# Reordering of the last phase (third norm, FFN, output) across the tensor, scalar and vector streams, with the third-norm channel sum moved from GpSimd to the vector engine

A Trainium2 kernel in raw Bass, reviewed for correctness before it was run.

## The reference

~~~python
import numpy as np
import jax
import jax.numpy as jnp
def _softmax(x, axis=-1):
    return jax.nn.softmax(x, axis=axis)
def _gelu(x):
    return jax.nn.gelu(x, approximate=True)
def _silu(x):
    return jax.nn.silu(x)
def _sigmoid(x):
    return jax.nn.sigmoid(x)
def _layernorm(x, axis=-1, eps=1e-05):
    m = jnp.mean(x, axis=axis, keepdims=True)
    v = jnp.var(x, axis=axis, keepdims=True)
    return (x - m) / jnp.sqrt(v + eps)
def _scatter_add(tgt, idx, src, axis=0):
    return tgt.at[idx].add(src)
def _segment_sum(src, seg, n):
    return jax.ops.segment_sum(src, seg, n)
kernel_name = 'mk_vit_tower_d1_tok_img1024_r4_432049'
def setup_inputs(seed: int=0):
    np.random.seed(seed)
    _w = jnp.asarray
    def _rec_inputs():
        import jax
        import jax.numpy as jnp
        _rk = jax.random.key(seed)
        x = -0.000125008 + 0.999885 * jax.random.normal(jax.random.fold_in(_rk, 1), (4, 512, 256, 4), jnp.float32)
        return x
    x = _rec_inputs()
    def _L0_tok_setup():
        import jax, jax.numpy as jnp
        import numpy as np
        key = jax.random.key(seed)
        k1, k2, k3 = jax.random.split(key, 3)
        B, H, I, O, Dp1 = (4, 512, 256, 256, 4)
        x = jax.random.normal(k1, (B, H, I, Dp1), dtype=jnp.float32)
        weight = 0.1 * jax.random.normal(k2, (O, Dp1), dtype=jnp.float32)
        weighted_sum = 0.1 * jax.random.normal(k3, (O, I), dtype=jnp.float32)
        return {'x': x, 'weight': weight, 'weighted_sum': weighted_sum}
    _L0_tok_all = _L0_tok_setup()
    _L0_tok_in = {k: v for k, v in _L0_tok_all.items() if k in ('weight', 'weighted_sum')}
    del _L0_tok_all
    def _L0_attn_setup():
        import jax, jax.numpy as jnp
        import numpy as np
        DIM = 256
        HEADS = 16
        HIDDEN = 512
        EPS = 1e-06
        def _rmsnorm(x, scale):
            norm = jnp.linalg.norm(x, axis=-1, keepdims=True)
            return x * (scale * (x.shape[-1] ** 0.5 + EPS) / norm)
        key = jax.random.key(seed)
        ks = jax.random.split(key, 8)
        B, N, C = (4, 1024, DIM)
        s = 0.02
        return {'x': jax.random.normal(ks[0], (B, N, C), dtype=jnp.float32), 'scale1': jnp.ones((C,), jnp.float32), 'scale2': jnp.ones((C,), jnp.float32), 'gamma': jnp.ones((C,), jnp.float32), 'qkv_w': jax.random.normal(ks[1], (3 * C, C), jnp.float32) * s, 'proj_w': jax.random.normal(ks[2], (C, C), jnp.float32) * s, 'proj_b': jnp.zeros((C,), jnp.float32), 'conv1_w': jax.random.normal(ks[3], (HIDDEN, C), jnp.float32) * s, 'conv1_b': jnp.zeros((HIDDEN,), jnp.float32), 'conv2_w': jax.random.normal(ks[4], (C, HIDDEN), jnp.float32) * s, 'conv2_b': jnp.zeros((C,), jnp.float32)}
    _L0_attn_all = _L0_attn_setup()
    _L0_attn_in = {k: v for k, v in _L0_attn_all.items() if k in ('scale1', 'scale2', 'gamma', 'qkv_w', 'proj_w', 'proj_b', 'conv1_w', 'conv1_b', 'conv2_w', 'conv2_b')}
    del _L0_attn_all
    def _L0_ffn_setup():
        import jax, jax.numpy as jnp
        import numpy as np
        B, N, D = (4, 512, 256)
        SPARSITY = 0.01
        key = jax.random.key(seed)
        k1, k2, k3 = jax.random.split(key, 3)
        x = jax.random.normal(k1, (B, N, D), dtype=jnp.float32)
        spatial = jax.random.normal(k2, (D, D), dtype=jnp.float32) * 0.02
        freq = jnp.fft.fft(spatial, axis=-1)
        k = int(D * SPARSITY)
        mag = jnp.abs(freq)
        kth = jax.lax.top_k(mag, k)[0][:, -1:]
        w_sparse = jnp.where(mag >= kth, freq, 0.0 + 0j)
        bias = jax.random.normal(k3, (D,), dtype=jnp.float32) * 0.01
        return {'x': x, 'w_freq_real': jnp.real(w_sparse).astype(jnp.float32), 'w_freq_imag': jnp.imag(w_sparse).astype(jnp.float32), 'bias': bias}
    _L0_ffn_all = _L0_ffn_setup()
    _L0_ffn_in = {k: v for k, v in _L0_ffn_all.items() if k in ('w_freq_real', 'w_freq_imag', 'bias')}
    del _L0_ffn_all
    return {'x': x, 'L0_tok_weight': _L0_tok_in['weight'], 'L0_tok_weighted_sum': _L0_tok_in['weighted_sum'], 'L0_attn_scale1': _L0_attn_in['scale1'], 'L0_attn_scale2': _L0_attn_in['scale2'], 'L0_attn_gamma': _L0_attn_in['gamma'], 'L0_attn_qkv_w': _L0_attn_in['qkv_w'], 'L0_attn_proj_w': _L0_attn_in['proj_w'], 'L0_attn_proj_b': _L0_attn_in['proj_b'], 'L0_attn_conv1_w': _L0_attn_in['conv1_w'], 'L0_attn_conv1_b': _L0_attn_in['conv1_b'], 'L0_attn_conv2_w': _L0_attn_in['conv2_w'], 'L0_attn_conv2_b': _L0_attn_in['conv2_b'], 'L0_ffn_w_freq_real': _L0_ffn_in['w_freq_real'], 'L0_ffn_w_freq_imag': _L0_ffn_in['w_freq_imag'], 'L0_ffn_bias': _L0_ffn_in['bias']}
def reference(x, L0_tok_weight, L0_tok_weighted_sum, L0_attn_scale1, L0_attn_scale2, L0_attn_gamma, L0_attn_qkv_w, L0_attn_proj_w, L0_attn_proj_b, L0_attn_conv1_w, L0_attn_conv1_b, L0_attn_conv2_w, L0_attn_conv2_b, L0_ffn_w_freq_real, L0_ffn_w_freq_imag, L0_ffn_bias):
    import jax
    import jax.numpy as jnp
    def _L0_tok_ref(x, weight, weighted_sum):
        import jax, jax.numpy as jnp
        import numpy as np
        return jnp.einsum('bhid,oi,od->bho', x, weighted_sum, weight)
    def _L0_attn_ref(x, scale1, scale2, gamma, qkv_w, proj_w, proj_b, conv1_w, conv1_b, conv2_w, conv2_b):
        import jax, jax.numpy as jnp
        import numpy as np
        DIM = 256
        HEADS = 16
        HIDDEN = 512
        EPS = 1e-06
        def _rmsnorm(x, scale):
            norm = jnp.linalg.norm(x, axis=-1, keepdims=True)
            return x * (scale * (x.shape[-1] ** 0.5 + EPS) / norm)
        B, N, C = x.shape
        h, d = (HEADS, C // HEADS)
        xn = _rmsnorm(x, scale1)
        qkv = jnp.einsum('bnc,fc->bnf', xn, qkv_w)
        qkv = qkv.reshape(B, N, 3, h, d).transpose(2, 0, 3, 1, 4)
        q, k, v = (qkv[0], qkv[1], qkv[2])
        phi = lambda t: jnp.exp(-0.5 * t * t)
        q, k = (phi(q), phi(k))
        kv = jnp.einsum('bhnd,bhne->bhde', k, v)
        z = 1.0 / (jnp.einsum('bhnd,bhd->bhn', q, k.sum(2)) + 1e-06)
        out = jnp.einsum('bhnd,bhde,bhn->bhne', q, kv, z)
        out = out.transpose(0, 2, 1, 3).reshape(B, N, C)
        attn = jnp.einsum('bnc,oc->bno', out, proj_w) + proj_b
        x = x + gamma * attn
        xn2 = _rmsnorm(x, scale2)
        hdd = jax.nn.gelu(jnp.einsum('bnc,hc->bnh', xn2, conv1_w) + conv1_b, approximate=False)
        mlp = jnp.einsum('bnh,ch->bnc', hdd, conv2_w) + conv2_b
        return x + gamma * mlp
    def _L0_ffn_ref(x, w_freq_real, w_freq_imag, bias):
        import jax, jax.numpy as jnp
        import numpy as np
        B, N, D = (4, 512, 256)
        SPARSITY = 0.01
        w = jax.lax.complex(w_freq_real, w_freq_imag)
        x_freq = jnp.fft.fft(x, axis=-1)
        y_freq = jnp.einsum('bnd,do->bno', x_freq, w)
        y = jnp.real(jnp.fft.ifft(y_freq, axis=-1))
        return y + bias
    h = _L0_tok_ref(x, L0_tok_weight, L0_tok_weighted_sum)
    h = h + _L0_attn_ref(_layernorm(h, axis=-1), L0_attn_scale1, L0_attn_scale2, L0_attn_gamma, L0_attn_qkv_w, L0_attn_proj_w, L0_attn_proj_b, L0_attn_conv1_w, L0_attn_conv1_b, L0_attn_conv2_w, L0_attn_conv2_b)
    h = h + _L0_ffn_ref(_layernorm(h, axis=-1), L0_ffn_w_freq_real, L0_ffn_w_freq_imag, L0_ffn_bias)
    return h
_drawn_inputs = setup_inputs
def setup_inputs(seed=0):
    import zlib
    import numpy as np
    out = dict(_drawn_inputs(seed))
    spreads = {'L0_attn_scale1': (1.0, 0.6),
     'L0_attn_scale2': (1.0, 0.6),
     'L0_attn_gamma': (1.0, 0.547),
     'L0_attn_proj_b': (0.0, 0.1),
     'L0_attn_conv1_b': (0.0, 0.431),
     'L0_attn_conv2_b': (0.0, 0.1)}
    factors = {'L0_attn_qkv_w': 8.0, 'L0_attn_proj_w': 8.0, 'L0_ffn_bias': 8.0}
    for name, (base, spread) in spreads.items():
        noise = np.random.default_rng([zlib.crc32(name.encode()), seed]).standard_normal(out[name].shape)
        drawn = base * np.exp(spread * noise) if base else spread * noise
        out[name] = jnp.asarray(drawn.astype(out[name].dtype))
    for name, factor in factors.items():
        out[name] = (out[name] * factor).astype(out[name].dtype)
    return out
~~~

## The kernel before

This version passed the check below.

Parts that the change does not touch are left out, as marked.

~~~python
from contextlib import ExitStack
import concourse.bass as bass
from concourse import mybir
F32 = mybir.dt.float32
F32R = mybir.dt.float32r
ALU = mybir.AluOpType
ACT = mybir.ActivationFunctionType
P = 128
B = 4
T = 512
TT = T // P
C = 256
CH = C // P
D = 4
HID = 512
HT = HID // P
DH = 16
HPH = P // DH
LN_EPS = 1e-5
RMS_GAIN = C ** 0.5 + 1e-6
DEN_EPS = 1e-6
V_SCALE1, V_SCALE2, V_GAMMA, V_PROJB, V_CONV2B, V_FFNB, V_CONV1B, V_END = 0, 2, 4, 6, 8, 10, 12, 16
TOK_BANK = 0
MEAN1_BANK, STAT_BANK, RNORM_BANK, RSTD_BANK = 2, 3, 4, 5
DFT_U_BANK, DFT_V_BANK = 6, 7
QKV_BANKS = (0, 1, 6, 7)
KV_BANK = 2
Z_BANK = 4
RMS_BANK = 0
CONV1_BANK = 6
FFN_BANKS = (0, 2)
# ... lines 32 to 34 left out
DFT_M_BANK = 2
DEN_COL, SS1_COL, SS2_COL, SS3_COL = 0, 64, 72, 80
def build(nc, x, ws, w, vec, qkv_w, proj_w, conv1_w, conv2_w, dft, freq, out):
    with ExitStack() as ctx:
        def sb(name, shape, dt=F32):
            return ctx.enter_context(nc.sbuf_tensor(name, shape, dt))
        def sem(name):
            return ctx.enter_context(nc.semaphore(name))
# ... lines 43 to 68 left out
        xn_lo = sb("xn_lo", [P, B, CH, T], F32R)
        hsum = sb("hsum", [P, T])
        ws_sb = hsum
        hc = sb("hc", [P, CH, T])
        sq = sb("sq", [P, CH, T])
# ... lines 74 to 108 left out
        ps = ctx.enter_context(nc.psum_tensor("ps", [P, 8, T], F32))
# ... lines 110 to 139 left out
        sq2_ready, ss2_done, st2_ready, rn2_ready, bc2_done, xn2_ready, xn2hi_ready, xn2lo_ready, hx_ready = (
            sem(n) for n in ("sq2_ready", "ss2_done", "st2_ready", "rn2_ready", "bc2_done", "xn2_ready",
                             "xn2hi_ready", "xn2lo_ready", "hx_ready"))
        c1_done, gelu_ready, gehi_ready, gelo_ready, c2_done, h1_ready = (
            sem(n) for n in ("c1_done", "gelu_ready", "gehi_ready", "gelo_ready", "c2_done", "h1_ready"))
        hsum3_ready, mean3_done, hc3_ready, sq3_ready, ss3_done, st3_ready, rn3_ready, bc3_done = (
            sem(n) for n in ("hsum3_ready", "mean3_done", "hc3_ready", "sq3_ready", "ss3_done", "st3_ready",
                             "rn3_ready", "bc3_done"))
        n_ready, nhi_ready, nlo_ready, ffn_done, out_ready = (
# ... lines 149 to 185 left out
        def _(pe):
# ... lines 187 to 225 left out
            def bc2(b):
# ... lines 227 to 231 left out
                broadcast(RMS_BANK, rn2[:]).then_inc(bc2_done, 1)
            def bc3(b):
                pe.wait_ge(rn3_ready, b + 1)
                if b >= 2:
# ... lines 236 to 343 left out
            def attention(b):
# ... lines 345 to 347 left out
                for o in range(CH):
# ... lines 349 to 352 left out
                    mm.then_inc(attn_done, 1)
            def conv1(b, j):
                n = HT * b + j
                if j == 0:
# ... lines 357 to 368 left out
            def conv2(b):
                if b == 0:
                    pe.wait_ge(wlo_ready, CONV2 + 1)
                for o in range(CH):
                    if b == 0:
                        pe.wait_ge(x1_ready, CH * (B - 1) + o + 1)
                    else:
                        pe.wait_ge(h1_ready, CH * (b - 1) + o + 1)
                    for j in range(HT):
                        if o == 0:
# ... lines 379 to 382 left out
                    mm.then_inc(c2_done, 1)
            def ffn(b):
                pe.wait_ge(nlo_ready, b + 1)
                if b == 0:
# ... lines 387 to 399 left out
            def mean1(b):
                pe.wait_ge(hsum1_ready, b + 1)
                if b >= 1:
                    pe.wait_ge(hc1_ready, b)
                nc.tensor.matmul(ps[:, MEAN1_BANK, :], mean_w[:], hsum[:], start=True, stop=True).then_inc(mean1_done, 1)
            def ss1(b):
                if b >= 1:
                    pe.wait_ge(st1_ready, b)
                square_sums(b, sq, sqsum1_ready, SS1_COL, ss1_done)
            def ss2(b):
# ... lines 410 to 413 left out
                square_sums(b, sq2, sqsum2_ready, SS2_COL, ss2_done)
            def mean3(b):
                pe.wait_ge(hsum3_ready, b + 1)
                if b == 0:
                    pe.wait_ge(v_ready, TT * B)
# ... lines 419 to 422 left out
                else:
                    pe.wait_ge(hc3_ready, b)
                nc.tensor.matmul(ps[:, MEAN2_BANKS[b], :], mean_w[:], hsum[:], start=True, stop=True).then_inc(mean3_done, 1)
            def ss3(b):
                if b == 0:
                    pe.wait_ge(st2_ready, B)
# ... lines 429 to 444 left out
            mean1(3)
            dft_uv(1)
            qkv(0, 0)
            ss1(3)
            qkv(0, 1)
            dft_m()
            bc1(3)
            for j in range(2, TT + CH):
                qkv(0, j)
            for b in range(1, B):
                qkv(b, 0)
                qkv(b, 1)
                kv(b - 1)
                if b == 3:
                    ss2(0)
                qkv(b, 2)
                kv_turn(b - 1)
                denominators(b - 1)
                if b >= 2:
                    attention(b - 2)
                qkv(b, 3)
                kv_proj(b - 1)
                z_channels(b - 1)
                if b == 3:
                    bc2(0)
                qkv(b, 4)
                if b == 3:
                    ss2(1)
                qkv(b, 5)
            kv(3)
            attention(2)
            kv_turn(3)
            bc2(1)
            conv1(0, 0)
            denominators(3)
            conv1(0, 1)
            kv_proj(3)
            ss2(2)
            conv1(0, 2)
            z_channels(3)
            conv1(0, 3)
            conv1(1, 0)
            bc2(2)
            conv1(1, 1)
            attention(3)
            conv1(1, 2)
            conv1(1, 3)
            conv2(0)
            ss2(3)
            for j in range(HT):
                conv1(2, j)
            bc2(3)
            mean3(0)
            conv2(1)
            ss3(0)
            conv1(3, 0)
            conv1(3, 1)
            ffn(0)
            bc3(0)
            conv1(3, 2)
            conv1(3, 3)
            mean3(1)
            conv2(2)
            ss3(1)
            ffn(1)
            bc3(1)
            conv2(3)
            mean3(2)
            ffn(2)
            ss3(2)
            mean3(3)
            bc3(2)
            ffn(3)
            ss3(3)
            bc3(3)
        @block.scalar
        def _(act):
            def copy(dst, src, done):
                nc.scalar.activation(dst, src, ACT.Copy).then_inc(done, 1)
            def wtok_split(d):
                act.wait_ge(wtok_ready, d + 1)
                copy(wtok_hi[:, d, :], wtok[:, d, :], wtok_hi_ready)
            def x_split(b, d):
                act.wait_ge(x_in[d], 16 * (b + 1))
                if b >= 1:
                    act.wait_ge(tok_chunk, D * (b - 1) + d + 1)
                copy(xhi_ring[:, d, :], x_ring[:, d, :], xhi_ready)
            def h_out(b):
                for o in range(CH):
                    if o == 0:
                        act.wait_ge(tok_half0, b + 1)
                    else:
                        act.wait_ge(tok_chunk, D * (b + 1))
                    copy(h[:, o, b * T:(b + 1) * T], ps[:, TOK_BANK + o, :], h_ready)
            def square1(b):
                act.wait_ge(hc1_ready, b + 1)
                if b >= 1:
                    act.wait_ge(ss1_done, b)
                nc.scalar.activation(sq[:], hc[:], ACT.Square).then_inc(sq1_ready, 1)
            def xn_split(b):
                act.wait_ge(xn_ready, b + 1)
                copy(xn_hi[:, b], hc[:], xnhi_ready)
            def weight_split(n, dst, src):
                act.wait_ge(wscaled, n + 1)
                copy(dst, src, whi_ready)
            def k_square(b, t):
                act.wait_ge(qkv_done, (TT + CH) * b + t + 1)
                if b >= 2:
                    act.wait_ge(kv_done, b - 1)
                if b == 0 and t == 0:
                    act.wait_ge(m_done, 1)
                nc.scalar.activation(k[:, b % 2, t, :], ps[:, QKV_BANKS[((TT + CH) * b + t) % 4], 0:C],
                                     ACT.Square).then_inc(ksq_ready, 1)
            def k_exp(b):
                act.wait_ge(ksq_ready, TT * (b + 1))
                nc.scalar.activation(k[:, b % 2], k[:, b % 2], ACT.Exp, scale=-0.5).then_inc(k_ready, 1)
            def q_square(b, o):
                act.wait_ge(qkv_done, (TT + CH) * b + TT + o + 1)
                if b >= 2:
                    act.wait_ge(qzlo_ready, b - 1)
                elif b == 0 and o == 0:
                    act.wait_ge(wlo_ready, CONV2 + 1)
                nc.scalar.activation(q[:, b % 2, o, :], ps[:, QKV_BANKS[((TT + CH) * b + TT + o) % 4], :],
                                     ACT.Square).then_inc(qsq_ready, 1)
            def q_exp(b):
                act.wait_ge(qsq_ready, CH * (b + 1))
                nc.scalar.activation(q[:, b % 2], q[:, b % 2], ACT.Exp, scale=-0.5).then_inc(q_ready, 1)
            def z_expand(b):
# ... lines 573 to 601 left out
            def gelu_hi(b, j):
# ... lines 603 to 605 left out
                copy(ghi[:, b % 2, j, :], g[:, j, :], gehi_ready)
            def square3(b):
                act.wait_ge(hc3_ready, b + 1)
                if b >= 1:
                    act.wait_ge(ss3_done, b)
                nc.scalar.activation(sq[:], hc[:], ACT.Square).then_inc(sq3_ready, 1)
            def h1_split(b):
                act.wait_ge(h1_ready, CH * (b + 1))
                copy(xn_hi[:, b], tok(h, b), nhi_ready)
            def ffn_out(b, o):
                act.wait_ge(ffn_done, CH * b + o + 1)
                if b == 0 and o == 0:
# ... lines 618 to 644 left out
                    x_split(b + 2, 1)
                if b == 0:
                    weight_split(QKV, qkv_hi[:].rearrange("p c n -> p (c n)"), stage[:, 0:CH * 3 * C])
                if b == 1:
                    weight_split(CONV1, c1_hi[:].rearrange("p c n -> p (c n)"), stage[:, 0:CH * HID])
                if b + 2 < B:
                    x_split(b + 2, 2)
            m_split()
            k_square(0, 0)
            k_square(0, 1)
            k_square(0, 2)
            k_square(0, 3)
            k_exp(0)
            xn_split(3)
            q_square(0, 0)
            q_square(0, 1)
            q_exp(0)
            for b in range(1, B):
                k_square(b, 0)
                k_square(b, 1)
                if b == 3:
                    square2(0)
                k_square(b, 2)
                z_expand(b - 1)
                k_square(b, 3)
                if b == 3:
                    square2(1)
                g_split(b - 1)
                k_exp(b)
                qz_split(b - 1)
                q_square(b, 0)
                q_square(b, 1)
                q_exp(b)
            def gelus(b, *tiles):
                for j in tiles:
                    gelu(b, j)
                    gelu_hi(b, j)
            xn2_split(0)
            square2(2)
            gelus(0, 0)
            z_expand(3)
            gelus(0, 1)
            xn2_split(1)
            g_split(3)
            gelus(0, 2)
            qz_split(3)
            gelus(0, 3)
            gelus(1, 0)
            xn2_split(2)
            gelus(1, 1)
            square2(3)
            gelus(1, 2, 3)
            gelus(2, 0)
            h1_split(0)
            gelus(2, 1, 2, 3)
            xn2_split(3)
            square3(0)
            gelus(3, 0)
            h1_split(1)
            gelus(3, 1)
            ffn_out(0, 0)
            ffn_out(0, 1)
            gelus(3, 2, 3)
            square3(1)
            h1_split(2)
            ffn_out(1, 0)
            ffn_out(1, 1)
            h1_split(3)
            square3(2)
            ffn_out(2, 0)
            ffn_out(2, 1)
            square3(3)
            ffn_out(3, 0)
            ffn_out(3, 1)
        @block.gpsimd
        def _(pool):
            def constants():
                nc.gpsimd.memset(ones[:], 1.0).then_inc(consts_ready, 1)
                nc.gpsimd.memset(mean_w[:], 1.0 / C).then_inc(consts_ready, 1)
                nc.gpsimd.memset(minus_half[:], -0.5).then_inc(consts_ready, 1)
                nc.gpsimd.memset(ident[:], 0.0).then_inc(id_zeroed, 1)
                nc.gpsimd.memset(headmask[:], 1.0).then_inc(mask_step, 1)
                pool.wait_ge(id_zeroed, 1)
                nc.gpsimd.affine_select(out=ident[:], in_=ident[:], compare_op=ALU.not_equal, fill=1.0, base=0,
                                        pattern=[[-1, P]], channel_multiplier=1).then_inc(consts_ready, 1)
                m3 = headmask[:].rearrange("p (a d) -> p a d", d=DH)
                pool.wait_ge(mask_step, 1)
                nc.gpsimd.affine_select(out=m3, in_=m3, compare_op=ALU.is_ge, fill=0.0, base=0,
                                        pattern=[[-DH, HPH], [0, DH]], channel_multiplier=1).then_inc(mask_step, 1)
                pool.wait_ge(mask_step, 2)
                nc.gpsimd.affine_select(out=m3, in_=m3, compare_op=ALU.is_ge, fill=0.0, base=DH - 1,
                                        pattern=[[DH, HPH], [0, DH]], channel_multiplier=-1).then_inc(consts_ready, 1)
            def wtok_lo_split(d):
                pool.wait_ge(wtok_hi_ready, d + 1)
                nc.gpsimd.tensor_tensor(wtok_lo[:, d, :], wtok[:, d, :], wtok_hi[:, d, :].bitcast(F32),
                                        ALU.subtract).then_inc(wtok_lo_ready, 1)
            def gains():
                pool.wait_ge(vec_in, 16)
                nc.gpsimd.tensor_scalar(gain[:], vecs[:, V_SCALE1:V_SCALE1 + 4], RMS_GAIN, 1.0, ALU.mult,
                                        ALU.mult).then_inc(gains_ready, 1)
                for n, col in enumerate((V_PROJB, V_CONV2B)):
                    nc.gpsimd.tensor_tensor(gbias[:, 2 * n:2 * n + 2], vecs[:, col:col + 2],
                                            vecs[:, V_GAMMA:V_GAMMA + 2], ALU.mult).then_inc(gains_ready, 1)
            def scale_weights(n, width, loaded):
                pool.wait_ge(loaded, 16)
                for c in range(CH):
                    rows = stage[:, c * width:(c + 1) * width]
                    last = nc.gpsimd.tensor_scalar(rows, rows, gain[:, 2 * n + c:2 * n + c + 1], 1.0, ALU.mult,
                                                   ALU.mult)
                    if c == 0:
                        last.then_inc(mask_step, 1)
                last.then_inc(wscaled, 1)
            def weight_lo(n, dst, hi, src):
                pool.wait_ge(whi_ready, n + 1)
                nc.gpsimd.tensor_tensor(dst, src, hi.bitcast(F32), ALU.subtract).then_inc(wlo_ready, 1)
            def rn1_pow(b):
                for n in range(2):
                    pool.wait_ge(st1_ready, b + 1)
                    if b >= 1:
                        pool.wait_ge(bc1_done, 2 * (b - 1) + n + 1)
                    cols = slice(n * TT, (n + 1) * TT)
                    nc.gpsimd.tensor_tensor(rn1[:, cols], st1[:, cols], minus_half[:, cols],
                                            ALU.pow).then_inc(rn1_ready, 1)
            def u_bias(b):
                pool.wait_ge(u_ready, b + 1)
                for c in range(CH):
                    a = u[:, c, b * T:(b + 1) * T]
                    nc.gpsimd.tensor_scalar(a, a, gbias[:, c:c + 1], 1.0, ALU.add, ALU.mult).then_inc(ub_ready, 1)
            def xn_lo_split(b):
                pool.wait_ge(xnhi_ready, b + 1)
                nc.gpsimd.tensor_tensor(xn_lo[:, b], hc[:], xn_hi[:, b].bitcast(F32),
                                        ALU.subtract).then_inc(xnlo_ready, 1)
            def rn_pow(b, st, ready, rn, used, done):
                pool.wait_ge(ready, b + 1)
                if b >= 1:
                    pool.wait_ge(used, b)
                nc.gpsimd.tensor_tensor(rn[:], st[:], minus_half[:, 0:TT], ALU.pow).then_inc(done, 1)
            def hsum3(b):
                pool.wait_ge(h1_ready, CH * (b + 1))
                if b >= 1:
                    pool.wait_ge(mean3_done, b)
                nc.gpsimd.tensor_tensor(hsum[:], h[:, 0, b * T:(b + 1) * T], h[:, 1, b * T:(b + 1) * T],
                                        ALU.add).then_inc(hsum3_ready, 1)
            def square_sum(b, squares, ready, done):
                pool.wait_ge(ready, b + 1)
                nc.gpsimd.tensor_tensor(squares[:, 0, :], squares[:, 0, :], squares[:, 1, :], ALU.add).then_inc(done, 1)
            def rn2_pow(b):
                rn_pow(b, st2, st2_ready, rn2, bc2_done, rn2_ready)
            def rn3_pow(b):
                rn_pow(b, st3, st3_ready, rn3, bc3_done, rn3_ready)
            constants()
            for d in range(D):
                wtok_lo_split(d)
            gains()
            pool.wait_ge(gains_ready, 3)
            scale_weights(0, 3 * C, qkv_in)
            for b in range(B):
                square_sum(b, sq, sq1_ready, sqsum1_ready)
                rn1_pow(b)
                if b == 0:
                    weight_lo(QKV, qkv_lo[:].rearrange("p c n -> p (c n)"), qkv_hi[:].rearrange("p c n -> p (c n)"),
                              stage[:, 0:CH * 3 * C])
                    scale_weights(1, HID, c1_in)
                if b == 1:
                    weight_lo(CONV1, c1_lo[:].rearrange("p c n -> p (c n)"), c1_hi[:].rearrange("p c n -> p (c n)"),
                              stage[:, 0:CH * HID])
                    pool.wait_ge(c2_in, 16)
                    nc.gpsimd.nop().then_inc(wscaled, 1)
                if b == 3:
                    weight_lo(CONV2, c2_lo[:].rearrange("p c n -> p (c n)"), c2_hi[:].rearrange("p c n -> p (c n)"),
                              stage[:, 0:HT * C])
                if b >= 1:
                    u_bias(b - 1)
            pool.wait_ge(m_done, 1)
            for r in range(2):
                nc.gpsimd.memset(v[:, r, :, :, P:P + 1], 1.0).then_inc(v_ones, 1)
            xn_lo_split(3)
            u_bias(3)
            for b in range(B):
                square_sum(b, sq2, sq2_ready, sqsum2_ready)
                rn2_pow(b)
            for b in range(B):
                hsum3(b)
                square_sum(b, sq, sq3_ready, sqsum3_ready)
                rn3_pow(b)
        @block.vector
        def _(dve):
            def wtok_build(d):
                if d == 1:
                    dve.wait_ge(w_rest_in, 16)
                for c in range(CH):
                    last = nc.vector.tensor_tensor(wtok[:, d, c * C:(c + 1) * C], ws_sb[:, c * C:(c + 1) * C],
                                                   w_bc[:, d, :], ALU.mult)
                last.then_inc(wtok_ready, 1)
            def x_lo_split(b, d):
                dve.wait_ge(xhi_ready, D * b + d + 1)
                nc.vector.tensor_tensor(xlo_ring[:, d, :], x_ring[:, d, :], xhi_ring[:, d, :].bitcast(F32),
                                        ALU.subtract).then_inc(xlo_ready, 1)
            def hsum1(b):
                dve.wait_ge(h_ready, CH * (b + 1))
                if b >= 1:
                    dve.wait_ge(mean1_done, b)
                nc.vector.tensor_tensor(hsum[:], h[:, 0, b * T:(b + 1) * T], h[:, 1, b * T:(b + 1) * T],
                                        ALU.add).then_inc(hsum1_ready, 1)
            def mean_bank(bank):
                return ps[:, bank:bank + 1, :].to_broadcast([P, CH, T])
            def center1(b):
                dve.wait_ge(mean1_done, b + 1)
                if b >= 1:
                    dve.wait_ge(xnlo_ready, b)
                nc.vector.tensor_tensor(hc[:], tok(h, b), mean_bank(MEAN1_BANK), ALU.subtract).then_inc(hc1_ready, 1)
            def stats1(b):
                dve.wait_ge(ss1_done, b + 1)
                if b >= 1:
                    dve.wait_ge(rn1_ready, 2 * b)
                nc.vector.tensor_copy(st1[:, 0:TT], ps[:, STAT_BANK, SS1_COL:SS1_COL + TT])
                nc.vector.tensor_scalar(st1[:, TT:2 * TT], ps[:, STAT_BANK, SS1_COL:SS1_COL + TT], 1.0 / C, LN_EPS,
                                        ALU.mult, ALU.add).then_inc(st1_ready, 1)
            def normalize1(b):
                dve.wait_ge(sq1_ready, b + 1)
                dve.wait_ge(bc1_done, 2 * b + 2)
                nc.vector.tensor_tensor(tok(u, b), hc[:], mean_bank(RSTD_BANK), ALU.mult).then_inc(u_ready, 1)
                dve.wait_ge(u_ready, b + 1)
                nc.vector.tensor_tensor(hc[:], hc[:], mean_bank(RNORM_BANK), ALU.mult).then_inc(xn_ready, 1)
            def xn_lo_split(b):
                dve.wait_ge(xnhi_ready, b + 1)
                nc.vector.tensor_tensor(xn_lo[:, b], hc[:], xn_hi[:, b].bitcast(F32),
                                        ALU.subtract).then_inc(xnlo_ready, 1)
            def neg_b():
                dve.wait_ge(dft_in, 32)
                nc.vector.tensor_scalar(neg_b_sb, freq_sb[:, 1], -1.0, None, ALU.mult).then_inc(negb_ready, 1)
            def uv_center(n):
                a = uv[:, n]
                dve.wait_ge(uv_done, n + 1)
                nc.vector.tensor_copy(a.rearrange("p c n -> p (c n)"), ps[:, DFT_U_BANK + n, :]).then_inc(uv_raw, 1)
                dve.wait_ge(uv_raw, n + 1)
                nc.vector.reduce_sum(row_sum[:, n], a, axis=mybir.AxisListType.X).then_inc(uv_sum, 1)
# ... lines 882 to 917 left out
            def reciprocals(b):
                dve.wait_ge(den_done, b + 1)
                nc.vector.tensor_scalar(den[:], ps[:, STAT_BANK, DEN_COL:DEN_COL + TT * CH * HPH], DEN_EPS, None,
                                        ALU.add).then_inc(den_ready, 1)
                dve.wait_ge(den_ready, b + 1)
                if b >= 1:
                    dve.wait_ge(zx_ready, b)
                nc.vector.reciprocal(z[:], den[:]).then_inc(z_ready, 1)
            def scale_q(b):
                dve.wait_ge(zt_done, b + 1)
                nc.vector.tensor_tensor(q[:, b % 2], q[:, b % 2], ps[:, Z_BANK:Z_BANK + CH, :],
                                        ALU.mult).then_inc(qz_ready, 1)
            def qz_lo_split(b):
                dve.wait_ge(qzhi_ready, b + 1)
                nc.vector.tensor_tensor(qz_lo[:, b % 2], q[:, b % 2], qz_hi[:, b % 2].bitcast(F32),
                                        ALU.subtract).then_inc(qzlo_ready, 1)
            def g_lo_split(b):
                dve.wait_ge(ghi_ready, b + 1)
                nc.vector.tensor_tensor(g_lo[:].rearrange("p c n -> p (c n)"), ps[:, KV_BANK, :],
                                        g_hi[:].rearrange("p c n -> p (c n)").bitcast(F32),
                                        ALU.subtract).then_inc(glo_ready, 1)
            def x1(b):
                for o in range(CH):
                    dve.wait_ge(attn_done, CH * b + o + 1)
                    dve.wait_ge(ub_ready, CH * b + o + 1)
                    a = u[:, o, b * T:(b + 1) * T]
                    nc.vector.scalar_tensor_tensor(out=a, in0=ps[:, Z_BANK + o, :],
                                                   scalar=vecs[:, V_GAMMA + o:V_GAMMA + o + 1], in1=a,
                                                   op0=ALU.mult, op1=ALU.add).then_inc(x1_ready, 1)
            def stats2(b):
                dve.wait_ge(ss2_done, b + 1)
                if b >= 1:
                    dve.wait_ge(rn2_ready, b)
                nc.vector.tensor_copy(st2[:], ps[:, STAT_BANK, SS2_COL:SS2_COL + TT]).then_inc(st2_ready, 1)
            def normalize2(b):
                dve.wait_ge(bc2_done, b + 1)
                if b >= 1:
                    dve.wait_ge(xn2lo_ready, b)
                nc.vector.tensor_tensor(xn2, tok(u, b), mean_bank(RMS_BANK), ALU.mult).then_inc(xn2_ready, 1)
            def xn2_lo_split(b):
                dve.wait_ge(xn2hi_ready, b + 1)
                nc.vector.tensor_tensor(xn_lo[:, b], xn2, xn_hi[:, b].bitcast(F32), ALU.subtract).then_inc(xn2lo_ready, 1)
            def h_plus_x1(b):
                dve.wait_ge(x1_ready, CH * (b + 1))
                for o in range(CH):
                    cols = slice(b * T, (b + 1) * T)
                    nc.vector.scalar_tensor_tensor(out=h[:, o, cols], in0=u[:, o, cols], scalar=gbias[:, 2 + o:3 + o],
                                                   in1=h[:, o, cols], op0=ALU.add, op1=ALU.add).then_inc(hx_ready, 1)
            def gelu_split(b, j):
                dve.wait_ge(gehi_ready, HT * b + j + 1)
                nc.vector.tensor_tensor(glo[:, b % 2, j, :], g[:, j, :], ghi[:, b % 2, j, :].bitcast(F32),
                                        ALU.subtract).then_inc(gelo_ready, 1)
            def h1(b):
                for o in range(CH):
                    dve.wait_ge(c2_done, CH * b + o + 1)
                    dve.wait_ge(hx_ready, CH * b + o + 1)
                    a = h[:, o, b * T:(b + 1) * T]
                    nc.vector.scalar_tensor_tensor(out=a, in0=ps[:, CONV2_BANK + o, :],
                                                   scalar=vecs[:, V_GAMMA + o:V_GAMMA + o + 1], in1=a,
                                                   op0=ALU.mult, op1=ALU.add).then_inc(h1_ready, 1)
            def center3(b):
                dve.wait_ge(mean3_done, b + 1)
                if b >= 1:
                    dve.wait_ge(sq3_ready, b)
                nc.vector.tensor_tensor(hc[:], tok(h, b), mean_bank(MEAN2_BANKS[b]), ALU.subtract).then_inc(hc3_ready, 1)
            def stats3(b):
                dve.wait_ge(ss3_done, b + 1)
                if b >= 1:
                    dve.wait_ge(rn3_ready, b)
                nc.vector.tensor_scalar(st3[:], ps[:, STAT_BANK, SS3_COL:SS3_COL + TT], 1.0 / C, LN_EPS,
                                        ALU.mult, ALU.add).then_inc(st3_ready, 1)
            def h1_lo_split(b):
                dve.wait_ge(nhi_ready, b + 1)
                nc.vector.tensor_tensor(xn_lo[:, b], tok(h, b), xn_hi[:, b].bitcast(F32),
                                        ALU.subtract).then_inc(nlo_ready, 1)
            def result(b):
                a = fout[b % 2]
                dve.wait_ge(ffn_taken, CH * (b + 1))
                dve.wait_ge(bc3_done, b + 1)
                dve.wait_ge(nlo_ready, b + 1)
                nc.vector.tensor_tensor(a, a, mean_bank(RSTD2_BANK), ALU.mult).then_inc(scaled, 1)
                dve.wait_ge(scaled, b + 1)
                for o in range(CH):
                    ho = h[:, o, b * T:(b + 1) * T]
                    nc.vector.scalar_tensor_tensor(out=ho, in0=a[:, o, :], scalar=vecs[:, V_FFNB + o:V_FFNB + o + 1],
                                                   in1=ho, op0=ALU.add, op1=ALU.add).then_inc(out_ready, 1)
            dve.wait_ge(ws_in, 16)
            dve.wait_ge(w_in, 16)
            wtok_build(0)
            wtok_build(1)
            for d in range(D):
                x_lo_split(0, d)
                if d + 2 < D:
                    wtok_build(d + 2)
            for d in range(3):
                x_lo_split(1, d)
            for b in range(B):
                hsum1(b)
                if b >= 1:
                    normalize1(b - 1)
                if b + 1 < B:
                    x_lo_split(b + 1, 3)
                if b >= 1:
                    xn_lo_split(b - 1)
                center1(b)
                if b + 2 < B:
                    x_lo_split(b + 2, 0)
                    x_lo_split(b + 2, 1)
                if b == 1:
                    neg_b()
                if b == 3:
                    uv_center(0)
                    uv_center(1)
                stats1(b)
                if b + 2 < B:
                    x_lo_split(b + 2, 2)
            v_copy(0, 0)
            v_copy(0, 1)
            m_lo_split()
            v_copy(0, 2)
            v_copy(0, 3)
            normalize1(3)
            for b in range(1, B):
                v_copy(b, 0)
                v_copy(b, 1)
                kv_mask(b - 1)
                if b == 3:
                    stats2(0)
                v_copy(b, 2)
                kvt_out(b - 1)
                reciprocals(b - 1)
                if b >= 2:
                    x1(b - 2)
                v_copy(b, 3)
                g_lo_split(b - 1)
                scale_q(b - 1)
                if b == 3:
                    normalize2(0)
                qz_lo_split(b - 1)
            stats2(1)
            kv_mask(3)
            xn2_lo_split(0)
            x1(2)
            kvt_out(3)
            normalize2(1)
            reciprocals(3)
            gelu_split(0, 0)
            xn2_lo_split(1)
            g_lo_split(3)
            gelu_split(0, 1)
            stats2(2)
            scale_q(3)
            gelu_split(0, 2)
            qz_lo_split(3)
            gelu_split(0, 3)
            normalize2(2)
            xn2_lo_split(2)
            gelu_split(1, 0)
            gelu_split(1, 1)
            x1(3)
            gelu_split(1, 2)
            gelu_split(1, 3)
            h_plus_x1(0)
            h1(0)
            stats2(3)
            gelu_split(2, 0)
            h1_lo_split(0)
            gelu_split(2, 1)
            gelu_split(2, 2)
            h_plus_x1(1)
            gelu_split(2, 3)
            normalize2(3)
            center3(0)
            xn2_lo_split(3)
            h1(1)
            gelu_split(3, 0)
            h1_lo_split(1)
            stats3(0)
            gelu_split(3, 1)
            result(0)
            h_plus_x1(2)
            gelu_split(3, 2)
            gelu_split(3, 3)
            center3(1)
            h_plus_x1(3)
            h1(2)
            h1_lo_split(2)
            stats3(1)
            result(1)
            h1(3)
            h1_lo_split(3)
            center3(2)
            stats3(2)
            center3(3)
            result(2)
            stats3(3)
            result(3)
def kernel(**inputs):
    import numpy as np
    import concourse.bacc as bacc
    from concourse.bass_utils import run_bass_kernel_spmd
    def halves(a):
        n = a.shape[0] // P
        return np.ascontiguousarray(a.reshape(n, P, -1).transpose(1, 0, 2).reshape(P, -1))
    get = {name: np.asarray(a) for name, a in inputs.items()}
    x = get["x"].reshape(B, T, CH, P, D).transpose(0, 4, 3, 2, 1)
    vectors = np.concatenate([get[n].reshape(-1, P).T for n in (
        "L0_attn_scale1", "L0_attn_scale2", "L0_attn_gamma", "L0_attn_proj_b", "L0_attn_conv2_b", "L0_ffn_bias",
        "L0_attn_conv1_b")], axis=1)
    angle = 2 * np.pi * (np.outer(np.arange(C), np.arange(C)) % C) / C
    arrays = {
        "x": np.ascontiguousarray(x.reshape(B, D, P, CH * T)),
        "ws": halves(get["L0_tok_weighted_sum"].T),
        "w": np.ascontiguousarray(np.broadcast_to(get["L0_tok_weight"].T.reshape(1, D * C), (P, D * C))),
        "vec": np.ascontiguousarray(vectors),
        "qkv_w": halves(get["L0_attn_qkv_w"].T),
        "proj_w": halves(get["L0_attn_proj_w"].T),
        "conv1_w": halves(get["L0_attn_conv1_w"].T),
        "conv2_w": halves(get["L0_attn_conv2_w"].T),
        "dft": np.concatenate([halves(np.cos(angle).astype(np.float32)), halves(np.sin(angle).astype(np.float32))], 1),
        "freq": np.concatenate([halves(get["L0_ffn_w_freq_real"]), halves(get["L0_ffn_w_freq_imag"])], 1),
    }
    nc = bacc.Bacc("TRN2", target_bir_lowering=False, num_devices=1)
    aps = {n: nc.dram_tensor(n, a.shape, F32, kind="ExternalInput").ap() for n, a in arrays.items()}
    out = nc.dram_tensor("out", (CH, P, B * T), F32, kind="ExternalOutput").ap()
    build(nc, out=out, **aps)
    result = run_bass_kernel_spmd(nc, [arrays], core_ids=[0])
    return np.ascontiguousarray(result.results[0]["out"].reshape(C, B, T).transpose(1, 2, 0))
~~~

## The change

The change shortens the tail of the kernel by starting each batch's third layer norm sooner. `hsum3` moves from GpSimd to the vector engine, directly behind the `h1` that feeds it, so that it no longer queues behind `rn3_pow`. The centering, squaring, statistics, FFN and result steps are then reordered on the tensor, scalar and vector streams, so that norm work of one batch fills gaps left by the GELU and conv work of another. The arithmetic is unchanged.

~~~diff
--- before.py
+++ after.py
@@ -495,28 +495,28 @@
                 conv1(2, j)
             bc2(3)
             mean3(0)
             conv2(1)
+            conv1(3, 0)
             ss3(0)
-            conv1(3, 0)
             conv1(3, 1)
             ffn(0)
+            conv1(3, 2)
             bc3(0)
-            conv1(3, 2)
             conv1(3, 3)
             mean3(1)
             conv2(2)
             ss3(1)
-            ffn(1)
-            bc3(1)
             conv2(3)
             mean3(2)
+            bc3(1)
+            ffn(1)
+            mean3(3)
+            ss3(2)
             ffn(2)
-            ss3(2)
-            mean3(3)
+            ss3(3)
             bc3(2)
             ffn(3)
-            ss3(3)
             bc3(3)
         @block.scalar
         def _(act):
             def copy(dst, src, done):
@@ -695,28 +695,28 @@
             square2(3)
             gelus(1, 2, 3)
             gelus(2, 0)
             h1_split(0)
-            gelus(2, 1, 2, 3)
+            gelus(2, 1, 2)
+            square3(0)
+            gelus(2, 3)
             xn2_split(3)
-            square3(0)
             gelus(3, 0)
             h1_split(1)
             gelus(3, 1)
             ffn_out(0, 0)
             ffn_out(0, 1)
+            square3(1)
             gelus(3, 2, 3)
-            square3(1)
             h1_split(2)
+            square3(2)
+            h1_split(3)
             ffn_out(1, 0)
             ffn_out(1, 1)
-            h1_split(3)
-            square3(2)
-            ffn_out(2, 0)
-            ffn_out(2, 1)
             square3(3)
-            ffn_out(3, 0)
-            ffn_out(3, 1)
+            for b in (2, 3):
+                for o in range(CH):
+                    ffn_out(b, o)
         @block.gpsimd
         def _(pool):
             def constants():
                 nc.gpsimd.memset(ones[:], 1.0).then_inc(consts_ready, 1)
@@ -778,14 +778,8 @@
                 pool.wait_ge(ready, b + 1)
                 if b >= 1:
                     pool.wait_ge(used, b)
                 nc.gpsimd.tensor_tensor(rn[:], st[:], minus_half[:, 0:TT], ALU.pow).then_inc(done, 1)
-            def hsum3(b):
-                pool.wait_ge(h1_ready, CH * (b + 1))
-                if b >= 1:
-                    pool.wait_ge(mean3_done, b)
-                nc.gpsimd.tensor_tensor(hsum[:], h[:, 0, b * T:(b + 1) * T], h[:, 1, b * T:(b + 1) * T],
-                                        ALU.add).then_inc(hsum3_ready, 1)
             def square_sum(b, squares, ready, done):
                 pool.wait_ge(ready, b + 1)
                 nc.gpsimd.tensor_tensor(squares[:, 0, :], squares[:, 0, :], squares[:, 1, :], ALU.add).then_inc(done, 1)
             def rn2_pow(b):
@@ -823,9 +817,8 @@
             for b in range(B):
                 square_sum(b, sq2, sq2_ready, sqsum2_ready)
                 rn2_pow(b)
             for b in range(B):
-                hsum3(b)
                 square_sum(b, sq, sq3_ready, sqsum3_ready)
                 rn3_pow(b)
         @block.vector
         def _(dve):
@@ -974,8 +967,14 @@
                     a = h[:, o, b * T:(b + 1) * T]
                     nc.vector.scalar_tensor_tensor(out=a, in0=ps[:, CONV2_BANK + o, :],
                                                    scalar=vecs[:, V_GAMMA + o:V_GAMMA + o + 1], in1=a,
                                                    op0=ALU.mult, op1=ALU.add).then_inc(h1_ready, 1)
+            def hsum3(b):
+                dve.wait_ge(h1_ready, CH * (b + 1))
+                if b >= 1:
+                    dve.wait_ge(mean3_done, b)
+                nc.vector.tensor_tensor(hsum[:], h[:, 0, b * T:(b + 1) * T], h[:, 1, b * T:(b + 1) * T],
+                                        ALU.add).then_inc(hsum3_ready, 1)
             def center3(b):
                 dve.wait_ge(mean3_done, b + 1)
                 if b >= 1:
                     dve.wait_ge(sq3_ready, b)
@@ -1077,39 +1076,43 @@
             x1(3)
             gelu_split(1, 2)
             gelu_split(1, 3)
             h_plus_x1(0)
+            stats2(3)
             h1(0)
-            stats2(3)
+            hsum3(0)
             gelu_split(2, 0)
             h1_lo_split(0)
             gelu_split(2, 1)
             gelu_split(2, 2)
             h_plus_x1(1)
+            center3(0)
             gelu_split(2, 3)
             normalize2(3)
-            center3(0)
             xn2_lo_split(3)
             h1(1)
+            hsum3(1)
             gelu_split(3, 0)
+            stats3(0)
             h1_lo_split(1)
-            stats3(0)
             gelu_split(3, 1)
+            h_plus_x1(2)
+            center3(1)
+            gelu_split(3, 2)
             result(0)
-            h_plus_x1(2)
-            gelu_split(3, 2)
             gelu_split(3, 3)
-            center3(1)
             h_plus_x1(3)
             h1(2)
+            hsum3(2)
+            stats3(1)
             h1_lo_split(2)
-            stats3(1)
+            center3(2)
+            h1(3)
+            hsum3(3)
             result(1)
-            h1(3)
             h1_lo_split(3)
-            center3(2)
+            center3(3)
             stats3(2)
-            center3(3)
             result(2)
             stats3(3)
             result(3)
 def kernel(**inputs):
~~~

## The check

The check is the build for the chip, then a run in the instruction-level simulator with its race detector on. The run must end, and the outputs must be finite and agree with the reference within bounds. The ways it can end:

A. it passes
B. a data race: two accesses to the same memory (SBUF, PSUM or DRAM) that nothing orders, a PSUM bank conflict among them
C. a semaphore race: a wait that different increments can meet, or an increment or clear that is not ordered with a wait and can change what the wait sees
D. deadlock or hang: instructions wait on each other for ever, whether the build finds the cycle, the simulator stops, or the run times out
E. NaN or inf turns up in an output or on the way
F. wrong values: finite, but they differ from the reference by more than the check allows
G. a read of memory that was never written or still holds another tile's data, or an access out of bounds
H. the build refuses the kernel: no space, an operand or instruction that the hardware rules do not allow, or a check of the builder such as low-precision accumulation
I. the chip stops the program with an error

## The review, before the run

The arithmetic, shapes and dtypes are untouched. The risk is order: four hand-synchronised streams now wait on each other in a new sequence.

**`hsum` on the vector engine.** `hsum3(b)` waits `h1_ready >= CH * (b + 1)`, which covers the same-engine read of `h`. It also waits `mean3_done >= b` before overwriting `hsum`. It increments `hsum3_ready` four times, as before. Safe.

**Third norm, batch 0.** `center3(0)` needs `mean3(0)`, which follows `conv1(2, 3)` and `bc2(3)` on the tensor engine.
- `conv1(2, 3)` is tile 11. With two conv1 banks it needs GELU tile 9, `gelu(2, 1)`, which the scalar engine runs before the moved `square3(0)`.
- `bc2(3)` needs `stats2(3)`, which now runs before `h1(0)`. `ss2(3)` follows `conv2(0)` and needs nothing from `h1(0)`.
- `xn2` cannot alias `hc`, because the old order already ran `center3(0)` between `normalize2(3)` and `xn2_lo_split(3)`.

No cycle here.

**Third norm, batch 1: least trust.** The new vector order is `h_plus_x1(2)`, `center3(1)`, `gelu_split(3, 2)`, `result(0)`. Before, `result(0)` came ahead of `center3(1)`. The new scalar order puts `square3(1)` ahead of `gelus(3, 2, 3)`; before, it came after. `center3(1)` blocks on `mean3_done >= 2`, so everything turns on what `mean3(1)` needs for its PSUM bank.

Banks at that point:
- 3 holds statistics.
- 4 and 5 hold conv2. `conv2(0)` waits on `x1`, which reads `Z_BANK + o`.
- 6 and 7 hold conv1.
- 0 and 2 hold the FFN (`FFN_BANKS = (0, 2)`).

A [P, 512] fp32 output fills a whole bank, so only bank 1 is left. `mean3(0)` fits bank 1, since it waits `v_ready, TT * B` and tile (3, 3) is the last V tile there. `bc3(0)` also needs a bank while conv1 and conv2 are live, so `RSTD2_BANK` is very likely 1 as well.

The hidden waits fit this. `bc3` has an extra wait only under `if b >= 2:`. That is what is needed if means 0 and 1 share the rstd bank, because `rn3_ready` then already implies that the centering read it. `mean3` has four hidden lines before `else: pe.wait_ge(hc3_ready, b)`. They fit one branch for b = 1 and one for b = 2.

With that layout `mean3(1)` must wait for `result(0)` to read the rstd row, that is `scaled >= 1`. The new order closes a cycle:
- `center3(1)` waits for `mean3_done` = 2.
- `mean3(1)` waits for `scaled` = 1.
- `scaled` is raised by `result(0)`, which sits behind `center3(1)` on the same in-order vector queue.

`mean3_done` stays at 1 and `scaled` at 0.

If mean 1 instead uses bank 6 or 7, it must wait for `gelu(3, 2)` or `gelu(3, 3)`. Those now sit behind `square3(1)`, which waits `hc3_ready >= 2` from `center3(1)`. That is also a cycle. If no wait exists, `mean3(1)` overwrites the row that `result(0)` reads, which gives wrong values. An FFN bank released by `ffn_out(0, o)` would escape, but nothing visible suggests it.

**Later batches, if batch 1 got through.**
- `center3(2)` needs `mean3(2)`, which follows `conv2(3)` and precedes `bc3(1)`. Its `hsum3(2)` is earlier on the vector engine.
- `result(1)` needs `ffn_out(1, *)`. That follows `square3(2)` and `h1_split(3)`, both fed earlier.
- `mean3(3)` follows `ffn(1)`, and `center3(3)` follows `result(1)`.
- `result(b - 1)` still precedes `stats3(b)` for b = 1 to 3, so `bc3(b)` cannot overwrite an rstd row still in use.
- `sq` and `hc` remain guarded by `ss3_done` and `sq3_ready`.

No cycle found.

**Counts and numerics.** Every increment still occurs as often as before, and the values are unchanged. No new uninitialised read or operand form appears: the moved add reads and writes SBUF fp32.

Chances: A 0.24, B 0.07, C 0.01, D 0.64, E 0.01, F 0.01, G 0.01, H 0.01, I 0.00.

Forecast: D

## The result

The version deadlocked.

~~~text
DeadlockException: Deadlock detected!
simulate(): machine quiescent with 10 timeline(s) still parked — deadlock:
  core 0 I-1085: parked on DeviceAcquire { device: Engine { engine: PE, component: WAIT_STAGE }, role: OTHER, parts: DeviceParts { mask: 65535, mode: 0 } }
  core 0 I-1085: parked on SemWait { wait: SyncWait { sync_type: semaphore, id: 121, ant_name: Some("scaled"), wait_mode: sem_ge_imm, wait_value: Some(1), wait_reg: None }, receive_overhead_ns: 29 }
  core 0 I-1087: parked on DeviceAcquire { device: Engine { engine: PE, component: WAIT_STAGE }, role: OTHER, parts: DeviceParts { mask: 65535, mode: 0 } }
  core 0 I-1542: parked on SemWait { wait: SyncWait { sync_type: semaphore, id: 197, ant_name: Some("hc3_ready"), wait_mode: sem_ge_imm, wait_value: Some(2), wait_reg: None }, receive_overhead_ns: 4 }
  core 0 I-1696: parked on SemWait { wait: SyncWait { sync_type: semaphore, id: 198, ant_name: Some("sq3_ready"), wait_mode: sem_ge_imm, wait_value: Some(2), wait_reg: None }, receive_overhead_ns: 35 }
  core 0 I-1698: parked on DeviceAcquire { device: Engine { engine: Pool, component: WAIT_STAGE }, role: OTHER, parts: DeviceParts { mask: 65535, mode: 0 } }
  core 0 I-2072: parked on SemWait { wait: SyncWait { sync_type: semaphore, id: 196, ant_name: Some("mean3_done"), wait_mode: sem_ge_imm, wait_value: Some(2), wait_reg: None }, receive_overhead_ns: 11 }
  core 0 I-94: parked on SemWait { wait: SyncWait { sync_type: semaphore, id: 207, ant_name: Some("out_ready"), wait_mode: sem_ge_imm, wait_value: Some(1), wait_reg: None }, receive_overhead_ns: 0 }
  Core 0: PE waits for DVE, DVE waits for PE.
  Core 0: PE is stuck at I-1085 (Matmult, kernel.py:425): scaled (Sem121) is 0 and must be >= 1. DVE I-2079 (TensorTensor, kernel.py:997) would add 1, but comes 4 instructions after I-2072, where DVE is stuck; 3 more instructions would add to it.
  Core 0: DVE is stuck at I-2072 (EventSemaphore, just before kernel.py:981): mean3_done (Sem196) is 1 and must be >= 2. PE I-1085 (Matmult, kernel.py:425) would add 1, but PE is stuck at it; 2 more instructions would add to it.
  Core 0: ACT is stuck at I-1542 (EventSemaphore, just before kernel.py:611): hc3_ready (Sem197) is 1 and must be >= 2. DVE I-2073 (TensorTensor, kernel.py:981) would add 1, but comes 1 instruction after I-2072, where DVE is stuck; 2 more instructions would add to it.
[cut]
~~~

## The repair

A later version passed the same check. Against the failing version:

~~~diff
--- before.py
+++ after.py
@@ -654,22 +654,22 @@
             k_square(0, 1)
             k_square(0, 2)
             k_square(0, 3)
             k_exp(0)
             xn_split(3)
             q_square(0, 0)
             q_square(0, 1)
             q_exp(0)
             for b in range(1, B):
+                if b == 3:
+                    square2(0)
                 k_square(b, 0)
                 k_square(b, 1)
-                if b == 3:
-                    square2(0)
                 k_square(b, 2)
                 z_expand(b - 1)
                 k_square(b, 3)
                 if b == 3:
                     square2(1)
                 g_split(b - 1)
                 k_exp(b)
                 qz_split(b - 1)
                 q_square(b, 0)
@@ -681,20 +681,20 @@
                     gelu_hi(b, j)
             xn2_split(0)
             square2(2)
             gelus(0, 0)
             z_expand(3)
             gelus(0, 1)
             xn2_split(1)
             g_split(3)
             gelus(0, 2)
+            gelus(0, 3)
             qz_split(3)
-            gelus(0, 3)
             gelus(1, 0)
             xn2_split(2)
             gelus(1, 1)
             square2(3)
             gelus(1, 2, 3)
             gelus(2, 0)
             h1_split(0)
             gelus(2, 1, 2)
             square3(0)
@@ -1090,21 +1090,21 @@
             normalize2(3)
             xn2_lo_split(3)
             h1(1)
             hsum3(1)
             gelu_split(3, 0)
             stats3(0)
             h1_lo_split(1)
             gelu_split(3, 1)
             h_plus_x1(2)
+            result(0)
             center3(1)
             gelu_split(3, 2)
-            result(0)
             gelu_split(3, 3)
             h_plus_x1(3)
             h1(2)
             hsum3(2)
             stats3(1)
             h1_lo_split(2)
             center3(2)
             h1(3)
             hsum3(3)
~~~

## Which parts matter

Each of these was run through the same check:

- only the part of the repair at lines 663 to 666 (from `k_square(b, 0)`) of the failing version: deadlocked, as before
- only the part of the repair at lines 690 to 691 (from `qz_split(3)`) of the failing version: deadlocked, as before
- only the part of the repair at lines 1099 to 1101 (from `center3(1)`) of the failing version: passed the check

## Why

The fault is the new order of these calls in the vector stream:

- `h_plus_x1(2)`
- `center3(1)`
- `gelu_split(3, 2)`
- `result(0)`

In the version before the change, `result(0)` stood ahead of `center3(1)`. The vector engine takes its queue in order, so `result(0)` now cannot start until `center3(1)` has gone.

In code order, the tensor stream issues `bc3(0)`, `conv1(3, 3)`, then `mean3(1)`. Counting the lines around the cut in `mean3` puts kernel.py:425 on its matmul. `mean3_done` is raised once per `mean3` call, and it stands at 1. So I-1085, which "would add 1", is `mean3(1)`. It waits for `scaled` >= 1, and `scaled` is 0.

`scaled` is raised once per `result`, by the multiply `nc.vector.tensor_tensor(a, a, mean_bank(RSTD2_BANK), ALU.mult).then_inc(scaled, 1)`. With `scaled` at 0, the next increment, from I-2079, belongs to `result(0)`.

On the vector engine, I-2072 comes earlier in the queue than I-2079. It is the wait `dve.wait_ge(mean3_done, b + 1)` of `center3(1)`, which needs 2.

So the vector engine holds the producer of `scaled` behind a wait for `mean3_done` = 2. The tensor engine holds the producer of `mean3_done` = 2 behind a wait for `scaled` = 1. This is the tool's "PE waits for DVE, DVE waits for PE."

The other parked streams follow from this:

- The scalar engine sits in `square3(1)`, waiting for `hc3_ready` >= 2, which `center3(1)` would raise.
- I-1696 waits for `sq3_ready` >= 2. By the code that is `square_sum(1, sq, ...)` on GpSimd, because the vector engine has not reached `center3(2)`, the only other place in the printed code that waits for that value.
- I-94 waits for the first `out_ready`, which `result(0)` raises in its last loop.

The repair that counts is the one at lines 1099 to 1101. It puts `result(0)` back ahead of `center3(1)`, and alone it passed the check. `result(0)` needs three things, and none of them waits for `center3(1)`:

- The FFN results: `ffn_out(0, 0)` and `ffn_out(0, 1)` stand ahead of `square3(1)` on the scalar engine.
- `bc3(0)`, which stands ahead of `mean3(1)` on the tensor engine.
- `nlo_ready` >= 1, from the earlier `h1_lo_split(0)`.

`scaled` therefore reaches 1, `mean3(1)` runs, and `center3(1)` follows. No wait was dropped, so this removes the cycle and does not silence the check.

The other two parts have nothing to do with the fault. The move of `square2(0)` and the swap of `gelus(0, 3)` with `qz_split(3)` each still deadlocked alone. The move of `hsum3` to the vector engine, the new place of `square3(1)` and the tensor-stream reordering all stay in the version that passed.

The evidence does not settle why `mean3(1)` waits for `scaled`. The lines inside `mean3` that would show it, and the values of `MEAN2_BANKS` and `RSTD2_BANK`, are left out. Sharing one PSUM bank between the mean and the rstd row would explain it. Dropping the wait instead of restoring the order was not run.

## On a chip

A chip would hang as well, because the two in-order queues and their semaphore waits belong to the program and not to the checker. This rests on the code and on the Trainium skill's page "Debugging Trainium Hangs", which names an unsatisfiable set of semaphore waits as a usual cause of a kernel hang and describes its end as an execution timeout. No chip run is shown.

## The review in hindsight

The review was right in letter and in cause. The step that decided it was noticing that `result(0)` had moved behind `center3(1)`, and then asking what `mean3(1)` needs before it can write its PSUM bank: "With that layout `mean3(1)` must wait for `result(0)` to read the rstd row, that is `scaled >= 1`." The tool names the same semaphores, the same values and the same pair of engines.

The wait itself stood in lines left out, so the review inferred it. It counted the occupied banks, found only bank 1 free, and read the extra branch `if b >= 2:` in `bc3` as a sign of a shared bank. It also worked through the case of a different bank and named a layout that would escape. The run confirms the wait on `scaled`. It does not confirm the bank number, which the review gave only as very likely.

## What to carry to other kernels

When calls are reordered on one in-order engine queue, take each call that moved ahead of another. Follow what it waits for through the other engines, and check that nothing on that path needs the call that now stands behind it. Include the waits that guard the reuse of a buffer or bank as well as the data dependencies: here one edge of the cycle was `mean3(1)` waiting for `scaled`, which is not an input of its matmul. Putting the one displaced call back in order was enough to clear the deadlock, with every other reordering kept.
